# A change to a kernel

A Trainium2 kernel in raw Bass. Each change is traced through the code before it is run; then its result is given, and at the end why.

## The inputs

From the reference program:

~~~python
kernel_name = 'mk_gps_d1_gnn_r8_82fce6'
~~~

The reference program's inputs, by name, type and shape:

~~~text
x: float32 [6250, 256]
src: int32 [106250]
dst: int32 [106250]
edge_attr_16: float32 [106250, 16]
L0_gnn_W1: float32 [256, 256]
L0_gnn_att_src1: float32 [8, 32]
L0_gnn_att_dst1: float32 [8, 32]
L0_gnn_W_e1: float32 [16, 256]
L0_gnn_att_e1: float32 [8, 32]
L0_gnn_b1: float32 [256]
L0_gnn_W2: float32 [256, 256]
L0_gnn_att_src2: float32 [8, 32]
L0_gnn_att_dst2: float32 [8, 32]
L0_gnn_W_e2: float32 [16, 256]
L0_gnn_att_e2: float32 [8, 32]
L0_gnn_b2: float32 [256]
L0_mix_W_qkv: float32 [256, 768]
L0_mix_b_qkv: float32 [768]
L0_mix_W_out: float32 [256, 256]
L0_mix_b_out: float32 [256]
L0_ffn_router_w1: float32 [256, 128]
L0_ffn_router_b1: float32 [128]
L0_ffn_router_w2: float32 [128, 6]
L0_ffn_router_b2: float32 [6]
L0_ffn_expert_w1: float32 [6, 256, 256]
L0_ffn_expert_b1: float32 [6, 256]
L0_ffn_expert_w2: float32 [6, 256, 256]
L0_ffn_expert_b2: float32 [6, 256]
L0_ffn_expert_w3: float32 [6, 256, 256]
L0_ffn_expert_b3: float32 [6, 256]
~~~

## The kernel

This version passes the check below. Parts that the changes do not touch are left out, as marked.

~~~python
from contextlib import ExitStack
import numpy as np
import concourse.bass as bass
from concourse import mybir
F32 = mybir.dt.float32
BF16 = mybir.dt.bfloat16
I32 = mybir.dt.int32
U32 = mybir.dt.uint32
ALU = mybir.AluOpType
ACT = mybir.ActivationFunctionType
AX = mybir.AxisListType
P = 128
N = 6250
E = 106250
F = 256
H = 8
C = F // H
D_EDGE = 16
NEXP = 6
NB = 50
NP = NB * P
GT = P // H
NG = -(-E // (P * GT))
T = NG * GT
EP = T * P
ROW = F + 2 * H
NPC = 3 * H
TW = F + H + NPC // 2
L = 2 * T
NFIX = -(-T // P)
# ... lines 31 to 37 left out
TH = (N - NEXP) // P + NEXP
# ... lines 39 to 49 left out
def build(nc, x, src_t, dst_t, dst_g, first_row, last_row, fix_t, fix_next, edge_b, W1, W2, att, we, cols, Wqkv, bqkv, Wout, rw1, rb1, rw2, rb2, ew1, eb1, ew2, eb2, ew3, eb3, out):
    with ExitStack() as top:
        def sb(name, shape, dt=F32, ctx=top):
            return ctx.enter_context(nc.sbuf_tensor(name, shape, dt))
# ... lines 54 to 57 left out
        table = [nc.dram_tensor(f"table{l}", (NP + l * NFIX * P, TW), F32).ap() for l in range(2)]
        node = nc.dram_tensor("node", (NP + NFIX * P, MW), F32).ap()
        rel_rows = nc.dram_tensor("rel_rows", (T, P), BF16).ap()
        marks = nc.dram_tensor("marks", (NG, GT, H, 2 * WIN), BF16).ap()
        turned_x = nc.dram_tensor("turned_x", (NCH, P, 2, CH), F32).ap()
        squares = nc.dram_tensor("squares", (NP, F), F32).ap()
        base = nc.dram_tensor("base", (NP, F), F32).ap()
        ident = sb("ident", [P, P])
        acc = sb("acc", [P, 2, NP])
# ... lines 67 to 73 stand in the diff
        islast = sb("islast", [P, T])
        first_sb = sb("first_sb", [1, T], I32)
        row_iota = sb("row_iota", [P, P])
        pcolf = sb("pcolf", [P, 1])
        pfar = sb("pfar", [P, 1])
        block_sb = sb("block_sb", [1, T], I32)
        fix_rows = sb("fix_rows", [P, NFIX], I32)
        fix_put = sb("fix_put", [P, NFIX], I32)
        hsel = sb("hsel", [P, 2, P])
        wext = sb("wext", [P, 2, 2, ROW])
        wedge = sb("wedge", [P, 2, H, H])
        gbias = sb("gbias", [P, 2, 2])
        wkq = sb("wkq", [P, 2, 2 * F])
        bkq = sb("bkq", [P, 2 * F])
# ... lines 88 to 94 stand in the diff
        negm = sb("negm", [P, NB])
        colw = sb("colw", [P, NB, 2])
        kx = sb("kx", [P, 2, F])
        ksums = sb("ksums", [P, 6])
        qs = sb("qs", [P, 4, NB])
        first(nc, sb, pb, sem, locals())
        for layer in range(2):
            edges(nc, sb, pb, sem, locals())
            if layer == 0:
                join(nc, sb, pb, sem, locals())
        mid = nc.dram_tensor("mid", (NP, MW), F32).ap()
# ... lines 106 to 111 left out
        who = sb("who", [P, TT], I32)
        owner = sb("owner", [1, TT + 6], I32)
        dispatch(nc, sb, pb, sem, locals())
        experts(nc, sb, pb, sem, locals())
def pieces_of(eng, row, high, rest):
    exact, parts = row[..., F + H:ROW], row[..., F + H:TW].bitcast(BF16)
# ... lines 118 to 120 left out
    eng.drain()
    eng.tensor_copy(parts[..., H:2 * H], rest)
    eng.tensor_copy(parts[..., 0:H], high)
    eng.drain()
# ... lines 125 to 131 stand in the diff
    x, table, turned_x, marks, rel_rows = v["x"], v["table"][0], v["turned_x"], v["marks"], v["rel_rows"]
    NGQ = NG // 4
    with ExitStack() as ctx:
        def tmp(name, shape, dt=F32):
            return sb("t_" + name, shape, dt, ctx)
# ... lines 137 to 142 left out
        row = tmp("row", [P, RR, 2, TW])
# ... lines 144 to 151 left out
        cols = tmp("cols", [P, 8])
# ... lines 153 to 262 left out
        def _(vec):
# ... lines 264 to 290 left out
            def distances():
# ... lines 292 to 301 left out
                nc.vector.scalar_tensor_tensor(fixf[:, 1], fixf[:, 2], float(NP), fixf[:, 1], ALU.add, ALU.mult)
# ... lines 303 to 306 left out
                nc.vector.tensor_tensor(rel[:], dst_sb[:], first_b[:], ALU.subtract).then_inc(s["rel"], 1)
                nc.vector.tensor_tensor(islast[:], dst_sb[:], last_b[:], ALU.is_equal)
            def limits():
                nc.vector.memset(begins[:], 1.0)
                vec.drain()
                nc.vector.tensor_tensor(begins[:, 1:L:2], first_b[:], last_b[:], ALU.not_equal)
                nc.vector.tensor_tensor(begins[:, 2:L:2], first_b[:, 1:T], last_b[:, 0:T - 1], ALU.not_equal)
# ... lines 314 to 320 stand in the diff
                nc.vector.memset(mk[:, :, 1, P:P + 1], 0.0)
                nc.vector.tensor_tensor(mk[:, :, 1, 1:P], dg[:, :, 1:P], dg[:, :, 0:P - 1], ALU.is_equal)
                vec.drain()
# ... lines 324 to 327 left out
            def edge_scores():
                for l, j in ((0, 0), (1, 3)):
                    nc.vector.tensor_tensor(prod[:, 0, :], we[:, l, :], att[:, j, :], ALU.mult)
                    vec.drain()
                    nc.vector.tensor_reduce(we_h[:, l, :], prod[:, 0, :].rearrange("p (h c) -> p h c", c=C), AX.X, ALU.add)
# ... lines 333 to 377 left out
            pieces = {4: distances, 5: limits, 6: limits_of_sums, 7: group_marks, 9: second_scores, 10: edge_scores,
# ... lines 379 to 412 left out
        def _(act):
# ... lines 414 to 426 left out
            def rows(n):
# ... lines 428 to 446 left out
        def _(pe):
# ... lines 448 to 467 left out
            def distances():
                pe.wait_ge(s["rel"], 1)
# ... lines 470 to 481 left out
            def products():
# ... lines 483 to 489 left out
                for a in range(2):
                    for b in range(2):
                        last = nc.tensor.matmul(late[0][:, F + a:F + a + 1], wo[:, b, a * P:a * P + P], cols[:, 6 + b:7 + b],
# ... lines 493 to 503 left out
                    products()
            row_products(NCH - 1)
def edges(nc, sb, pb, sem, v):
# ... lines 507 to 524 stand in the diff
        hot = tmp("hot", [P, RH, 4, P])
        hotT = tmp("hotT", [P, 4, 2, 4, P], BF16)
        relb = tmp("relb", [P, 2, GT, P], BF16)
        mark = tmp("mark", [P, 2, 2, WIN], BF16)
        xT = tmp("xT", [P, 2, 2, P])
        xr = tmp("xr", [P, 2, F])
        if layer == 0:
            xc = tmp("xc", [P, F])
# ... lines 533 to 539 stand in the diff
            kcols = tmp("kcols", [P, NB, 4])
            inv = tmp("inv", [P, 2])
        else:
# ... lines 543 to 559 stand in the diff
        turned_al = ps_al[:, NPC * GT:NPC * GT + P]
# ... lines 561 to 571 stand in the diff
        s_on = sem(f"e{layer}_on", ctx)
        ctx.callback(clear_semaphores, nc, [*s.values(), s_on])
        block = ctx.enter_context(nc.Block())
        @block.sync
        def _(sp):
            def fetch(g, q, i):
                sp.wait_ge(s["scores"], g + 1)
                sp.dma_start(relb[:, q], v["rel_rows"][bass.ds(g * GT, GT), :].unsqueeze(0).broadcast_to((P, GT, P))
                             ).then_inc(s[f"rel{q}"], 16)
                sp.dma_start(eattr[:, q], v["edge_b"][:, bass.ds(g * 2, 2), :]).then_inc(s[f"eattr{q}"], 16)
            def fetch_marks(g, q):
                if not isinstance(g, int) or g >= 2:
                    sp.wait_ge(s["prob"], g - 1)
                sp.dma_start(mark[:, q], marks[bass.ds(g, 1)].rearrange("a k h e -> (a k h) e").rearrange("p (m e) -> p m e", m=2)
# ... lines 586 to 590 left out
            for g in range(4):
                step(g, g % 2, g // 2)
                if g == 0:
                    sp.dma_start(dst_score[:], table[0:NP, F + H:TW].rearrange("(b p) f -> p b f", p=P)).then_inc(s["pieces"], 16)
            for i in range(2, NG // 2):
                for q in range(2):
                    step(2 * i + q, q, i)
            fetch_marks(NG - 1, 1)
# ... lines 599 to 614 stand in the diff
                slot = (4 * g + r) % RH
                if 4 * g + r >= RH:
                    vec.wait_ge(s["sum"], 8 * g + 2 * r)
# ... lines 618 to 626 stand in the diff
                    else:
                        vec.wait_ge(s["scores"], g + 2)
                for far, number in enumerate((v["pcolf"], v["pfar"])):
                    op = nc.vector.tensor_scalar(hotT[:, r, far], relb[:, q, 4 * r:4 * r + 4, :], number[:, 0:1], None,
                                                 ALU.is_equal)
                op.then_inc(s["hotT"], 1)
            def message(g, q, k):
                if k == 0:
                    vec.wait_ge(s["probT"], g + 1)
                if k % 2 == 0:
# ... lines 637 to 653 stand in the diff
                    vec.drain()
                nc.vector.scalar_tensor_tensor(lr[:], al[:], 0.2, al[:], ALU.mult, ALU.max).then_inc(s["leaky"], 1)
            def highest(g, q, i):
                vec.wait_ge(s[f"mark{q}"], 16 * i + 16)
                vec.wait_ge(s["turned"], g + 1)
                nc.vector.tensor_tensor_scan(peak[:], mark[:, q, 0, 0:P], turned_al, -BIG, ALU.add, ALU.max)
                vec.drain()
            def less_highest(g, q):
                nc.vector.tensor_tensor_scan(seg[:, ::-1], mark[:, q, 0, 1:P + 1][:, ::-1], peak[:, ::-1], -BIG, ALU.add, ALU.max)
                vec.drain()
                nc.vector.tensor_tensor(less[:], turned_al, seg[:], ALU.subtract).then_inc(s["less"], 1)
                nc.vector.tensor_copy(ends[:, bass.ds(g, 1), :, 0:1].rearrange("p a b c -> p (a b c)"), seg[:, 0:P:P - 1])
# ... lines 666 to 670 left out
            def whole(g, q):
                nc.vector.tensor_tensor_scan(tot[:, ::-1], mark[:, q, 0, 1:P + 1][:, ::-1], run[q][:, ::-1], -BIG, ALU.add, ALU.max)
                vec.drain()
                nc.vector.tensor_copy(ends[:, bass.ds(g, 1), :, 1:2].rearrange("p a b c -> p (a b c)"), tot[:, 0:P:P - 1])
                nc.vector.tensor_single_scalar(run[q], tot[:], 1e-16, ALU.add)
# ... lines 676 to 679 left out
            def probability(g, q):
                if not isinstance(g, int) or g > 0:
                    vec.wait_ge(s["probT"], g)
                nc.vector.tensor_tensor(prob[:], ex[q], seg[:], ALU.mult).then_inc(s["prob"], 1)
# ... lines 684 to 690 stand in the diff
                nc.vector.tensor_single_scalar(k2s[:], k2s[:], EPS_DIV, ALU.add)
                vec.drain()
                nc.vector.reciprocal(inv[:, 0:1], k2s[:])
                vec.drain()
                nc.vector.tensor_tensor(inv[:, 1:2], inv[:, 0:1], rstd[:, bass.ds(g, 1)], ALU.mult).then_inc(s["inv"], 1)
            def keys_sums():
                vec.wait_ge(s["cols"], NB + 1)
                nc.vector.tensor_reduce(ksums[:, 0:4], kcols[:].rearrange("p g c -> p c g"), AX.X, ALU.add)
            def mixed(g, q, i):
# ... lines 700 to 705 left out
                nc.vector.scalar_tensor_tensor(base[:, q], ps_b[:, F:2 * F], qs[:, 3, bass.ds(g, 1)], base[:, q],
                                               ALU.mult, ALU.add).then_inc(s["base"], 1)
            def scales():
# ... lines 709 to 719 left out
                nc.vector.tensor_tensor(ksums[:, 0:2], ksums[:, 0:2], inv[:], ALU.mult).then_inc(s["kxs"], 1)
            def key_values():
                vec.wait_ge(s["kv"], 1)
                for a in range(2):
                    op = nc.vector.scalar_tensor_tensor(kvw[:, a, :], bvwk[:], ksums[:, a:a + 1], ps_b[:, a * F:a * F + F],
                                                        ALU.mult, ALU.add)
                op.then_inc(s["kvw"], 1)
            def step(g, q, i, softmax=True, ahead=True):
                n, p = g + 1, 1 - q
                block_too = not isinstance(g, int) or g < NB
                for k in range(GT):
                    message(g, q, k)
                    if layer == 0 and 0 < g <= NB:
                        if k == 5:
                            keys_centred(g - 1)
                        if k == 13:
# ... lines 736 to 774 stand in the diff
            whole(0, 0)
# ... lines 776 to 782 stand in the diff
                step(2 * i, 0, i)
                step(2 * i + 1, 1, i)
            step(NG - 2, 0, NG // 2 - 1, ahead=False)
            step(NG - 1, 1, NG // 2 - 1, softmax=False, ahead=False)
            if layer == 0:
                keys_sums()
        @block.scalar
        def _(act):
            first = [act.alloc_register(f"e{layer}_act{k}") for k in range(GT)]
            def exps(g, q):
                act.wait_ge(s["less"], g + 1)
                nc.scalar.activation(ex[q], less[:], ACT.Exp).then_inc(s["ex"], 1)
            def windows(g, k, at):
                pair = 8 * g + k // 2
                act.wait_ge(s["sum"], pair + 9)
                for e in range(2):
                    act.wait_ge(s["window"], 16 * g + k + e + 1)
                    nc.scalar.activation(acc[:, :, bass.ds(at[k + e], P)], ps_sum[pair % 3][:, e], ACT.Copy).then_inc(s["window"], 1)
# ... lines 801 to 803 left out
            def fetch_block(g, q, i):
                if not isinstance(g, int) or g >= 2:
                    act.wait_ge(s["kq" if layer == 0 else "base"], g - 1 if layer == 0 else g)
                    if layer == 0:
                        act.wait_ge(s["xc"], g)
                act.dma_start(xT[:, q], turned_x[bass.ds(i, 1), :, :, q * P:q * P + P].rearrange("a p b n -> (a p) b n")
                             ).then_inc(s[f"xT{q}"], 16)
                act.dma_start(xr[:, q], x[bass.ds(g * P, P), :]).then_inc(s[f"x{q}"], 16)
                if layer == 1:
                    act.dma_start(q2[:, q], squares[bass.ds(g * P, P), :]).then_inc(s[f"q2{q}"], 16)
            def store_block(g, q):
                if layer == 0:
                    act.wait_ge(s["q2"], g + 1)
                    act.dma_start(squares[bass.ds(g * P, P), :], q2[:, q]).then_inc(s[f"qo{q}"], 16)
                else:
                    act.wait_ge(s["base"], g + 2)
                    act.dma_start(base_rows[bass.ds(g * P, P), :], base[:, q]).then_inc(s[f"bo{q}"], 16)
            def rows_centred(g, q, i):
                act.wait_ge(s[f"x{q}"], 16 * i + 16)
                act.wait_ge(s["kx"], g + 1)
                nc.scalar.activation(xc[:], xr[:, q], ACT.Identity, bias=negm[:, bass.ds(g, 1)]).then_inc(s["xc"], 1)
            def columns(g):
                act.wait_ge(s["kx"], g + 2)
                nc.scalar.activation(kcols[:, bass.ds(g, 1), :].rearrange("p a b -> p (a b)"), ps_a[:, 0:4], ACT.Copy
                                     ).then_inc(s["cols"], 1)
            def block_squares(g, q, i):
                act.wait_ge(s["kqc"], g + 1)
                nc.scalar.activation(k2[:], kq[:, F:2 * F], ACT.Square, accum_out=k2s[:]).then_inc(s["k2"], 1)
                if not isinstance(g, int) or g >= 2:
# ... lines 833 to 839 stand in the diff
                nc.scalar.activation(k4[:], k2[:], ACT.Square, scale=inv[:, 0:1]).then_inc(s["k2r"], 1)
            def squares_turned(g):
                act.wait_ge(s["q2T"], g + 1)
                nc.scalar.activation(q2T[:], ps_a[:, 0:2 * P].rearrange("p (a n) -> p a n", a=2), ACT.Copy).then_inc(s["q2c"], 1)
            def step(g, q, i, softmax=True):
                act.reg_load(first, first_sb[0:1, bass.ds(g * GT, GT)])
                at = [act.snap(first[k], min_val=0, max_val=N) for k in range(GT)]
                block_too = not isinstance(g, int) or g < NB
                for k in range(GT):
                    if k % 2 == 0:
                        windows(g, k, at)
                    if layer == 0:
# ... lines 852 to 861 left out
                    else:
                        if k == 7 and 0 < g <= NB:
                            store_block(g - 1, 1 - q)
                        if k == 11 and block_too:
# ... lines 866 to 881 stand in the diff
                step(2 * i, 0, i)
                step(2 * i + 1, 1, i)
            for g in range(NG - 4, NG - 1):
                step(g, g % 2, g // 2)
            step(NG - 1, 1, NG // 2 - 1, softmax=False)
            if layer == 0:
                act.wait_ge(s["kx"], NB + 1)
                nc.scalar.activation(kx[:], ps_b[:].rearrange("p (a f) -> p a f", a=2), ACT.Copy)
            for q in range(2):
                act.wait_ge(s[("qo" if layer == 0 else "bo") + str(q)], 16 * NB // 2)
        @block.tensor
        def _(pe):
            at_block = [pe.alloc_register(f"e{layer}_pe{k}") for k in range(GT)]
            def scores(g, q, r, i):
                if r == 0:
                    if not isinstance(g, int) or g > 0:
                        pe.wait_ge(s["less"], g)
                    pe.wait_ge(s["pieces"], 16)
                    pe.wait_ge(s[f"eattr{q}"], 16 * i + 16)
                    for a in range(2):
                        nc.tensor.matmul(parts_al[:, H * a:H * a + H, 0:H], eattr[:, q, a, :],
                                         wedge[:, layer], start=(a == 0), stop=False,
                                         skip_group_check=True)
                    pe.reg_load(at_block, v["block_sb"][0:1, bass.ds(g * GT, GT)])
                pe.wait_ge(s["hotT"], 4 * g + r + 1)
                for k in range(4):
                    m = 4 * r + k
                    b = pe.snap(at_block[m], min_val=0, max_val=N // P)
                    for far in range(2):
                        op = nc.tensor.matmul(parts_al[:, m, :], hotT[:, r, far, k, :],
                                              pieces[:, bass.ds(b + far, 1), :].rearrange("p a c -> p (a c)"), start=False,
                                              stop=(r == 3 and k == 3 and far == 1), skip_group_check=True)
                op.then_inc(s["scores" if r == 3 else "part"], 1)
            def turn_alpha(g):
                pe.wait_ge(s["leaky"], g + 1)
                nc.tensor.transpose(turned_al, lr[:], ident[:]).then_inc(s["turned"], 1)
            def turn_prob(g, q):
                pe.wait_ge(s["prob"], g + 1)
# ... lines 920 to 926 stand in the diff
                        op = nc.tensor.matmul(ps_sum[pair % 3][:, e, a], msg[:, (16 * g + k + e) % RM, a * P:a * P + P],
                                              hot[:, (4 * g + k // 4) % RH, (k + e) % 4], start=(e == 0 and a == 0), stop=True,
                                              skip_group_check=True)
                op.then_inc(s["sum"], 1)
            def keys(g, q, i):
                pe.wait_ge(s[f"xT{q}"], 16 * i + 16)
                if g > 0:
                    pe.wait_ge(s["kqc"], g)
                    pe.wait_ge(s["cols"], g)
                for a in range(2):
                    op = nc.tensor.matmul(ps_a[:], xT[:, q, a, :], wkq[:, a, :], start=(a == 0), stop=(a == 1))
                op.then_inc(s["kq"], 1)
            def key_sums(g):
                pe.wait_ge(s["xc"], g + 2)
                pe.wait_ge(s["k2r"], g + 1)
                pe.wait_ge(s["kqc"], min(g + 2, NB))
# ... lines 943 to 950 left out
                op.then_inc(s["kx"], 1)
            def turn_squares(g, q, i):
                pe.wait_ge(s[f"q2{q}"], 16 * i + 16)
# ... lines 954 to 957 left out
            def mix(g, q, i):
# ... lines 959 to 964 left out
                for a in range(2):
                    op = nc.tensor.matmul(ps_b[:, F:2 * F], q2T[:, a, :], kvw[:, a, :], start=(a == 0), stop=(a == 1),
                                          skip_group_check=True)
                op.then_inc(s["mix"], 1)
            def step(g, q, i, softmax=True, ahead=True):
                n, p, m, j = g + 1, 1 - q, g + 2, i + 1
                block_too = not isinstance(g, int) or g < NB
                for k in range(GT):
                    if k % 2 == 1:
                        totals(g, k - 1)
                    if layer == 0:
# ... lines 976 to 978 left out
                            keys(g, q, i)
                    elif block_too:
                        if k == 5:
# ... lines 982 to 993 stand in the diff
            pe.sem_inc(s["sum"], 8)
            pe.sem_inc(s["scores"], 2)
            if layer == 0:
                pe.sem_inc(s["cols"], 1)
                pe.wait_ge(s["xc"], 1)
                for a in range(2):
                    op = nc.tensor.matmul(ps_b[:, a * F:a * F + F], ident[:], xc[:], start=(a == 0), stop=False, skip_group_check=True)
                op.then_inc(s["kx"], 1)
            else:
                pe.sem_inc(s["q2c"], 1)
                pe.sem_inc(s["base"], 1)
                pe.wait_ge(s["kxs"], 1)
                for b in range(2):
                    for a in range(2):
                        op = nc.tensor.transpose(ps_a[:, b * F + a * P:b * F + a * P + P], kxs[:, a, b * P:b * P + P], ident[:])
                op.then_inc(s["kxT"], 1)
            ahead_of_all(0, 4)
            turn_alpha(0)
            if layer == 1:
                pe.wait_ge(s["kxc"], 1)
                for a in range(2):
                    for b in range(2):
                        op = nc.tensor.matmul(ps_b[:, a * F:a * F + F], kxT[:, b, a * P:a * P + P], vw[:, b, :],
                                              start=(b == 0), stop=(b == 1))
# ... lines 1018 to 1023 stand in the diff
            step(1, 1, 0)
            for i in range(1, NG // 2 - 1):
                step(2 * i, 0, i)
                step(2 * i + 1, 1, i)
            step(NG - 2, 0, NG // 2 - 1, ahead=False)
            step(NG - 1, 1, NG // 2 - 1, softmax=False, ahead=False)
# ... lines 1030 to 1041 stand in the diff
        top = tmp("top", [H, L])
        ex, weight = fwd, mx
        inv = tmp("inv", [H, T])
        a = tmp("a", [P, L])
        b = tmp("b", [P, 2, L])
# ... lines 1047 to 1049 left out
        row = tmp("row", [P, RR, 2, TW])
        fix = tmp("fix", [P, NFIX, TW])
# ... lines 1052 to 1074 left out
        def _(pool):
            ksums, qs, cst = v["ksums"], v["qs"], v["cst"]
# ... lines 1077 to 1088 left out
            for f in range(NFIX):
                n = min(P, T - f * P)
                pool.wait_ge(s["fixs"], 1 + (f == NFIX - 1))
                nc.gpsimd.indirect_dma_start(
                    out=result, out_offset=bass.IndirectOffsetOnAxis(ap=fix_put[0:n, f:f + 1], axis=0),
                    in_=fix[0:n, f, :], in_offset=None).then_inc(s["put"], 16)
            pool.wait_ge(s["put"], 16 * NFIX)
        @block.tensor
        def _(pe):
# ... lines 1098 to 1117 left out
            pe.sem_inc(s["row"], 2)
# ... lines 1119 to 1135 left out
            pe.wait_ge(s["inv"], 1)
# ... lines 1137 to 1142 left out
            for f in range(NFIX):
# ... lines 1144 to 1146 left out
                slot, k = divmod(f % 4, 2)
# ... lines 1148 to 1155 left out
        def _(act):
# ... lines 1157 to 1170 left out
            def rows(n, q, i):
# ... lines 1172 to 1181 left out
            act.sem_inc(s["on"], 1)
            act.sem_inc(s["rowc"], 2)
# ... lines 1184 to 1188 left out
            act.wait_ge(s["less"], 1)
# ... lines 1190 to 1192 left out
            rows(NCH - 1, 0, ROUNDS)
# ... lines 1194 to 1197 left out
            for f in range(NFIX):
                n = min(P, T - f * P)
                slot, k = divmod(f % 4, 2)
                act.wait_ge(s["fix"], f + 1)
# ... lines 1202 to 1207 stand in the diff
            nc.vector.tensor_tensor_scan(top[:, ::-1], sep[0:H, 1:L + 1][:, ::-1], fwd[:, ::-1], -BIG, ALU.add, ALU.max)
            vec.drain()
            nc.vector.tensor_tensor(top[:], mx[:], top[:], ALU.subtract).then_inc(s["less"], 1)
# ... lines 1211 to 1214 left out
            nc.vector.tensor_tensor(weight[:, 1:L:2], weight[:, 1:L:2], begins[0:H, 1:L:2], ALU.mult).then_inc(s["weight"], 1)
            vec.wait_ge(s["weight"], 1)
            nc.vector.tensor_tensor_scan(fwd[:], same[0:H, 0:L], weight[:], 0.0, ALU.mult, ALU.add)
            vec.drain()
            nc.vector.tensor_single_scalar(inv[:], fwd[:, 0:L:2], 1e-16, ALU.add)
            vec.drain()
            nc.vector.reciprocal(inv[:], inv[:]).then_inc(s["inv"], 1)
            for half in range(2):
# ... lines 1223 to 1229 left out
                nc.vector.tensor_tensor_scan(b[:, half], same[:, 0:L], a[:], 0.0, ALU.mult, ALU.add)
# ... lines 1231 to 1240 left out
            vec.wait_ge(s["fixc"], NFIX)
            pieces_of(nc.vector, fix[0:n, f], fix_high[0:n, f], fix_rest[0:n, f]).then_inc(s["fixs"], 1)
def last_join(nc, sb, pb, sem, v):
# ... lines 1244 to 1250 stand in the diff
    SHARED = 12
    FIXED = [("fix", j) for j in range(-(-NFIX // 2))]
    ORDER = [("row", c) for c in range(AT)] + FIXED + [("row", c) for c in range(AT, NCH)]
    NS = len(ORDER)
    KEEP = NEXP + 1
# ... lines 1256 to 1261 stand in the diff
        top = tmp("top", [H, L])
        ex, weight, inv = fwd, mx, sm[:, 0:T]
        a = tmp("a", [P, L])
        b = tmp("b", [P, 2, L])
# ... lines 1266 to 1274 left out
        at_i = tmp("at_i", [P, NFIX], I32)
        at = tmp("at", [P, 3, NFIX])
# ... lines 1277 to 1309 left out
        def _(sp):
            def fetch(c):
# ... lines 1312 to 1314 left out
                sp.dma_start(row[:, c % RX, :, F:2 * F], base[c * CH:c * CH + CH, :].rearrange("(b p) f -> p b f", p=P)
                             ).then_inc(s[f"part{c % RX}"], 16)
# ... lines 1317 to 1328 left out
        def _(pool):
            for f in range(NFIX):
                n = min(P, T - f * P)
                nc.gpsimd.indirect_dma_start(
                    out=fix[0:n, f, F:2 * F], out_offset=None, in_=base,
                    in_offset=bass.IndirectOffsetOnAxis(ap=fix_rows[0:n, f:f + 1], axis=0)).then_inc(s["fix_part"], 16)
# ... lines 1335 to 1343 left out
            for m in range(NS):
                kind, c = ORDER[m]
                pool.wait_ge(s["rowc"], m + 1)
                if kind == "row":
                    pool.wait_ge(s[f"part{c % RX}"], 16 * (c // RX) + 16)
                else:
                    pool.wait_ge(s["fix_part"], 16 * NFIX)
                rows = place(m)
                nc.gpsimd.tensor_tensor(rows[:, :, 0:F], rows[:, :, 0:F], rows[:, :, F:2 * F], ALU.add).then_inc(s["sum"], 1)
# ... lines 1353 to 1356 left out
        def _(pe):
# ... lines 1358 to 1366 left out
            def spread(j):
# ... lines 1368 to 1374 left out
                else:
                    pe.wait_ge(s["inv"], 1)
# ... lines 1377 to 1416 left out
            def logit(m):
# ... lines 1418 to 1422 left out
                for k in range(blocks):
                    at = (2 * c + k) * NEXP
# ... lines 1425 to 1455 left out
        def _(act):
# ... lines 1457 to 1475 left out
            def rows(m):
# ... lines 1477 to 1481 left out
                nc.scalar.activation(place(m)[:, :, 0:F], ps_row[0:n, 0:blocks * F].rearrange("p (k f) -> p k f", k=blocks),
                                     ACT.Copy).then_inc(s["rowc"], 1)
# ... lines 1484 to 1502 left out
            for m in range(NS + 4):
# ... lines 1504 to 1507 left out
                if m == 0:
                    act.wait_ge(s["less"], 1)
# ... lines 1510 to 1522 left out
        def _(vec):
            def lanes_of_fixed():
                nc.vector.tensor_single_scalar(at_i[:], fix_put[:], P - 1, ALU.bitwise_and)
                vec.drain()
                nc.vector.tensor_copy(at[:, 0], at_i[:])
                nc.vector.tensor_copy(at[:, 1], fix_put[:])
                vec.drain()
                nc.vector.tensor_tensor(at[:, 2], at[:, 1], at[:, 0], ALU.subtract)
                vec.drain()
                nc.vector.tensor_single_scalar(at[:, 1], at[:, 2], 1.0 / P, ALU.mult)
                nc.vector.memset(of_fix[:], 1.0)
                vec.drain()
                for f in range(NFIX):
# ... lines 1536 to 1541 stand in the diff
                nc.vector.tensor_tensor_scan(top[:, ::-1], sep[0:H, 1:L + 1][:, ::-1], fwd[:, ::-1], -BIG, ALU.add, ALU.max)
                vec.drain()
                nc.vector.tensor_tensor(top[:], mx[:], top[:], ALU.subtract).then_inc(s["less"], 1)
            def weights():
# ... lines 1546 to 1549 left out
                nc.vector.tensor_tensor(weight[:, 1:L:2], weight[:, 1:L:2], begins[0:H, 1:L:2], ALU.mult).then_inc(s["weight"], 1)
            def denominators():
                vec.wait_ge(s["weight"], 1)
                nc.vector.tensor_tensor_scan(top[:], same[0:H, 0:L], weight[:], 0.0, ALU.mult, ALU.add)
                vec.drain()
            def inverses():
                nc.vector.tensor_single_scalar(inv, top[:, 0:L:2], 1e-16, ALU.add)
                vec.drain()
                nc.vector.reciprocal(inv, inv).then_inc(s["inv"], 1)
# ... lines 1559 to 1570 left out
            def whole():
# ... lines 1572 to 1578 left out
                vec.sem_inc(s["total"], 1)
# ... lines 1580 to 1590 left out
            def moments(m):
                n, blocks = lanes(m)
                vec.wait_ge(s["sum"], m + 1)
# ... lines 1594 to 1645 left out
def dispatch(nc, sb, pb, sem, v):
    row_iota, logits, node, fix, fix_put = v["row_iota"], v["logits"], v["node"], v["fix"], v["fix_put"]
    who, owner = v["who"], v["owner"]
    RING = 3
    NQ = -(-NR // 4)
    with ExitStack() as ctx:
        def tmp(name, shape, dt=F32):
            return sb("d_" + name, shape, dt, ctx)
        prob = tmp("prob", [P, NB, NEXP])
# ... lines 1655 to 1692 left out
        s_iota, s_less, s_ex, s_gap, s_e, s_sel, s_ps, s_hot, s_scaled, s_used, s_who, s_weight, s_stored, s_in, s_put = (
            sem("d_" + n, ctx) for n in ("iota", "less", "ex", "gap", "e", "sel", "ps", "hot", "scaled", "used", "who",
# ... lines 1695 to 1699 left out
        def _(sp):
# ... lines 1701 to 1704 left out
            sp.dma_start(node[0:NP].rearrange("(b p) f -> p b f", p=P)[:, :, 2 * F:MW], weight[:]).then_inc(s_stored, 16)
# ... lines 1706 to 1708 left out
        def _(pool):
# ... lines 1710 to 1714 left out
            for f in range(NFIX):
                n = min(P, T - f * P)
                nc.gpsimd.indirect_dma_start(
                    out=node, out_offset=bass.IndirectOffsetOnAxis(ap=fix_put[0:n, f:f + 1], axis=0),
                    in_=fix[0:n, f, :], in_offset=None).then_inc(s_put, 16)
            pool.wait_ge(s_put, 16 * NFIX)
        @block.scalar
        def _(act):
            act.wait_ge(s_less, 1)
            nc.scalar.activation(prob[:], logits[:], ACT.Exp).then_inc(s_ex, 1)
# ... lines 1725 to 1758 left out
        def _(vec):
# ... lines 1760 to 1858 left out
            for c in range(NQ):
                n, q, at = of_chunk(c), c % RING, 4 * c
# ... lines 1861 to 1889 left out
def experts(nc, sb, pb, sem, v):
# ... lines 1891 to 1895 left out
    with ExitStack() as ctx:
        def tmp(name, shape, dt=F32):
            return sb("x_" + name, shape, dt, ctx)
# ... lines 1899 to 1915 left out
        def _(sp):
            sp.wait_ge(s["on"], 1)
            for to, width in ((mid, MW), (out, F)):
                sp.dma_start(to[NP - P:NP, :], z[:, 0, 0:width]).then_inc(s["pad"], 16)
                sp.dma_start(to[N:NP - P, :], z[0:NP - P - N, 0, 0:width]).then_inc(s["pad"], 16)
        @block.gpsimd
        def _(pool):
            nc.gpsimd.memset(z[:, 0, :], 0.0).then_inc(s["on"], 1)
            def fetch(t, of):
# ... lines 1925 to 1927 left out
                nc.gpsimd.indirect_dma_start(
                    out=y[:, u, :], out_offset=None, in_=of,
                    in_offset=bass.IndirectOffsetOnAxis(ap=who[:, t:t + 1], axis=0)).then_inc(s[f"y{u}"], 16)
            def fetch_sums(t):
                nc.gpsimd.indirect_dma_start(
                    out=z[:, t - TH, :], out_offset=None, in_=mid,
                    in_offset=bass.IndirectOffsetOnAxis(ap=who[:, t:t + 1], axis=0)).then_inc(s[f"z{t - TH}"], 16)
            def store(t):
# ... lines 1936 to 1939 left out
                if t < TH:
                    nc.gpsimd.indirect_dma_start(
                        out=mid, out_offset=bass.IndirectOffsetOnAxis(ap=who[:, t:t + 1], axis=0),
                        in_=y[:, u, :], in_offset=None, bounds_check=N - 1, oob_is_err=False).then_inc(s[f"put{u}"], 16)
                else:
                    nc.gpsimd.indirect_dma_start(
                        out=out, out_offset=bass.IndirectOffsetOnAxis(ap=who[:, t:t + 1], axis=0),
                        in_=y[:, u, 0:F], in_offset=None, bounds_check=N - 1, oob_is_err=False).then_inc(s[f"put{u}"], 16)
# ... lines 1948 to 1961 left out
        def _(act):
            regs = [act.alloc_register(f"x_act{k}") for k in range(RY)]
            act.sem_inc(s["ytc"], 2)
            act.sem_inc(s["h1c"], 2)
# ... lines 1966 to 1984 left out
        def _(vec):
            regs = [vec.alloc_register(f"x_vec{k}") for k in range(RY + 3)]
            def weights(k, e):
                nc.vector.tensor_copy(w[:, k % 2].rearrange("p m a f -> p m (a f)"),
                                      ew[:, 0:2, bass.ds(e, 1)].rearrange("p m e a f -> p m (e a f)")).then_inc(s["w"], 1)
# ... lines 1990 to 2022 left out
            vec.sem_inc(s["h2c"], 2)
            vec.sem_inc(s["oc"], 2)
# ... lines 2025 to 2031 left out
        def _(pe):
# ... lines 2033 to 2078 left out
            pe.sem_inc(s["h1"], 2)
            pe.sem_inc(s["h2"], 2)
            pe.sem_inc(s["o"], 1)
# ... lines 2082 to 2111 left out
        for part in ("w1", "b1", "w2", "b2") + (("w3", "b3") if to == "e" else ()):
# ... lines 2113 to 2123 left out
~~~

## The check

Each version is built for the chip and then run in the instruction-level simulator with its race detector on. The run must end, and the outputs must be finite and agree with the reference within bounds. A version can fail by a data race, a semaphore race, a deadlock, NaN or inf, wrong values, a read of memory that it has not written, or a refusal by the build. The simulator fills memory that was never written with NaN and refuses most reads of bytes that still belong to an earlier tile.

## Change 1, to the kernel above

~~~diff
--- before.py
+++ after.py
@@ -67,7 +67,6 @@
         ends = sb("ends", [P, NG, 2, 2])
         begins = sb("begins", [P, L + 1], BF16)
         ends_sep = sb("ends_sep", [P, L + 1], BF16)
-        ends_same = sb("ends_same", [P, L + 1], BF16)
         parts = sb("parts", [P, T, 2, 2])
         src_sb = sb("src_sb", [P, T + GT], I32)
         rel = sb("rel", [P, T])
@@ -88,7 +87,6 @@
         vw = sb("vw", [P, 2, F])
         vwi = sb("vwi", [P, 2, F])
         bvwk = sb("bvwk", [P, F])
-        kvw = sb("kvw", [P, 2, F])
         cst = sb("cst", [P, 4])
         mvs = sb("mvs", [P, NB, 2])
         rstd = sb("rstd", [P, NB])
@@ -125,7 +123,7 @@
     return eng.tensor_tensor(parts[..., 2 * H:NPC], rest, parts[..., H:2 * H], ALU.subtract)
 def first(nc, sb, pb, sem, v):
     ident, wext, wedge, gbias, cst = v["ident"], v["wext"], v["wedge"], v["gbias"], v["cst"]
-    begins, ends_sep, ends_same = v["begins"], v["ends_sep"], v["ends_same"]
+    begins, ends_sep = v["begins"], v["ends_sep"]
     src_sb, rel, islast = v["src_sb"], v["rel"], v["islast"]
     row_iota, hsel, wkq, bkq, vw, vwi = (v[k] for k in ("row_iota", "hsel", "wkq", "bkq", "vw", "vwi"))
     mvs, rstd, negm, colw, bvwk = v["mvs"], v["rstd"], v["negm"], v["colw"], v["bvwk"]
@@ -314,7 +312,6 @@
                 vec.drain()
             def limits_of_sums():
                 nc.vector.tensor_single_scalar(ends_sep[:], begins[:], -BIG, ALU.mult)
-                nc.vector.tensor_scalar(ends_same[:], begins[:], -1.0, 1.0, ALU.mult, ALU.add)
             def group_marks():
                 vec.wait_ge(s["marks_in"], 16)
                 nc.vector.memset(mk[:, :, 1, 0:1], 0.0)
@@ -507,18 +504,19 @@
     layer = v["layer"]
     ident, acc, ends = v["ident"], v["acc"], v["ends"]
     x, marks, turned_x, squares, base_rows = v["x"], v["marks"], v["turned_x"], v["squares"], v["base"]
-    wkq, bkq, vw, vwi, kvw, bvwk = (v[k] for k in ("wkq", "bkq", "vw", "vwi", "kvw", "bvwk"))
+    wkq, bkq, vw, vwi, bvwk = (v[k] for k in ("wkq", "bkq", "vw", "vwi", "bvwk"))
     rstd, negm, colw, kx, ksums, qs = (v[k] for k in ("rstd", "negm", "colw", "kx", "ksums", "qs"))
     parts, src_sb, rel, islast = v["parts"], v["src_sb"], v["rel"], v["islast"]
     first_sb, row_iota, wedge = v["first_sb"], v["row_iota"], v["wedge"]
     table = v["table"][layer]
-    RM = 10
-    RH = 5
+    RM = 12
+    RH = 4
+    RT = 5 * GT // 2
     with ExitStack() as ctx:
         def tmp(name, shape, dt=F32):
             return sb(f"e{layer}_{name}", shape, dt, ctx)
-        idx = tmp("idx", [P, 2, GT], I32)
-        rows = [tmp(f"rows{q}", [P, GT, TW]) for q in range(2)]
+        idx = tmp("idx", [P, 3, GT], I32)
+        rows = tmp("rows", [P, RT, TW])
         dst_score = tmp("dst_score", [P, NB, NPC // 2])
         pieces = dst_score[:].bitcast(BF16)
         eattr = tmp("eattr", [P, 2, 2, P])
@@ -533,7 +531,6 @@
             kq = tmp("kq", [P, 2 * F])
             k2 = tmp("k2", [P, F])
             q2 = tmp("q2", [P, 2, F])
-            q4 = tmp("q4", [P, F])
             k2r = tmp("k2r", [P, F])
             k4 = tmp("k4", [P, F])
             k2s = tmp("k2s", [P, 1])
@@ -543,17 +540,16 @@
             q2 = tmp("q2", [P, 2, F])
             q2T = tmp("q2T", [P, 2, P])
             base = tmp("base", [P, 2, F])
-            kxs = tmp("kxs", [P, 2, F])
-            kxT = tmp("kxT", [P, 2, F])
+            kvw = tmp("kvw", [P, 2, F])
             inv = tmp("inv", [P, 2])
         al = tmp("al", [P, P])
-        lr = tmp("lr", [P, P])
         peak = tmp("peak", [P, P])
         seg = tmp("seg", [P, P])
-        less = tmp("less", [P, P])
-        tot = tmp("tot", [P, P])
-        prob = tmp("prob", [P, P])
+        lr = less = al
+        tot = prob = peak
         msg = tmp("msg", [P, RM, F])
+        if layer == 1:
+            kxs, kxT = msg[:, 0:2, :], msg[:, 2:4, :]
         ps_al = pb(f"e{layer}_ps_al", [P, 512], ctx)
         ps_pr = [pb(f"e{layer}_ps_pr{q}", [P, 512], ctx) for q in range(2)]
         parts_al = ps_al[:, 0:NPC * GT].rearrange("p (k x) -> p k x", k=GT)
@@ -561,11 +557,11 @@
         run, ex, iota = ([ps[:, P * c:P * c + P] for ps in ps_pr] for c in (0, 1, 3))
         ps_sum = [pb(f"e{layer}_ps_sum{q}", [P, 2, 2, P], ctx) for q in range(3)]
         ps_a, ps_b = (pb(f"e{layer}_ps_{n}", [P, 512], ctx) for n in "ab")
-        names = ("idx", "rows0", "rows1", "pieces", "eattr0", "eattr1", "rel0", "rel1", "hotT", "part",
+        names = ("idx", "rows0", "rows1", "rows2", "pieces", "eattr0", "eattr1", "rel0", "rel1", "hotT", "part",
                  "scores", "leaky", "turned", "less", "ex", "prob", "probT", "msg", "sum", "window", "taken",
                  "mark0", "mark1", "x0", "x1", "xT0", "xT1")
         if layer == 0:
-            names += ("kq", "kqc", "xc", "k2", "q2", "inv", "k2r", "kx", "cols", "qo0", "qo1")
+            names += ("kq", "kqc", "xc", "k2", "q2", "q4", "inv", "k2r", "kx", "cols", "qo0", "qo1")
         else:
             names += ("q20", "q21", "q2T", "q2c", "mix", "base", "bo0", "bo1", "kxs", "kxT", "kxc", "kv", "kvw")
         s = {n: sem(f"e{layer}_{n}", ctx) for n in names}
@@ -599,16 +595,15 @@
         @block.gpsimd
         def _(pool):
             pool.sem_inc(s_on, 1)
-            def gather(g, q):
+            def gather(g):
                 pool.wait_ge(s["idx"], g + 1)
                 for k in range(GT):
                     pool.wait_ge(s["msg"], 16 * g + k + 1)
                     nc.gpsimd.indirect_dma_start(
-                        out=rows[q][:, k, :], out_offset=None, in_=table[0:NP],
-                        in_offset=bass.IndirectOffsetOnAxis(ap=idx[:, q, k:k + 1], axis=0)).then_inc(s[f"rows{q}"], 16)
-            for i in range(0, NG // 2):
-                for q in range(2):
-                    gather(2 * i + q, q)
+                        out=rows[:, (16 * g + k) % RT, :], out_offset=None, in_=table[0:NP],
+                        in_offset=bass.IndirectOffsetOnAxis(ap=idx[:, g % 3, k:k + 1], axis=0)).then_inc(s[f"rows{g % 3}"], 16)
+            for g in range(NG):
+                gather(g)
         @block.vector
         def _(vec):
             def one_hots(g, r, c):
@@ -618,9 +613,10 @@
                 nc.vector.tensor_copy(hot[:, slot, :, P - 1:P], islast[:, bass.ds(g * GT + 4 * r, 4)].unsqueeze(2))
                 nc.vector.tensor_tensor(hot[:, slot, :, 0:P - 1], iota[c][:, 0:P - 1].unsqueeze(1).broadcast_to((P, 4, P - 1)),
                                         rel[:, bass.ds(g * GT + 4 * r, 4)].unsqueeze(2).broadcast_to((P, 4, P - 1)), ALU.is_equal)
-            def turned_hots(g, q, r, i):
+            def turned_hots(g, r):
+                q = g % 2
                 if r == 0:
-                    vec.wait_ge(s[f"rel{q}"], 16 * i + 16)
+                    vec.wait_ge(s[f"rel{q}"], 16 * (g // 2) + 16)
                 if g > 0:
                     if r < 3:
                         vec.wait_ge(s["part"], 3 * g - 2 + r)
@@ -637,17 +633,20 @@
                     vec.wait_ge(s["sum"], 8 * g + k // 2 + 9 - RM // 2)
                 nc.vector.tensor_tensor(
                     msg[:, (16 * g + k) % RM, :].rearrange("p (h c) -> p h c", c=C),
-                    rows[q][:, k, 0:F].rearrange("p (h c) -> p h c", c=C),
+                    rows[:, (16 * g + k) % RT, 0:F].rearrange("p (h c) -> p h c", c=C),
                     ps_pr[q][:, H * k:H * k + H].unsqueeze(2).broadcast_to((P, H, C)), ALU.mult).then_inc(s["msg"], 1)
-            def indices(g, q):
-                nc.vector.tensor_copy(idx[:, q, :], src_sb[:, bass.ds(g * GT, GT)]).then_inc(s["idx"], 1)
-            def leaky(g, q, i, more=True):
-                vec.wait_ge(s[f"rows{q}"], 256 * i + 256)
-                if more:
-                    indices(g + 2, q)
+            def indices(g):
+                nc.vector.tensor_copy(idx[:, g % 3, :], src_sb[:, bass.ds(g * GT, GT)]).then_inc(s["idx"], 1)
+            def leaky(g):
+                vec.wait_ge(s[f"rows{g % 3}"], 256 * (g // 3) + 256)
+                if g + 3 < NG:
+                    indices(g + 3)
                 vec.wait_ge(s["scores"], g + 3)
                 by_tile = al[:].rearrange("p (k h) -> p k h", h=H)
-                nc.vector.tensor_tensor(by_tile, parts_al[:, :, 0:H], rows[q][:, :, F:F + H], ALU.add)
+                at = 16 * g % RT
+                for k0, k1 in ((0, GT),) if at + GT <= RT else ((0, RT - at), (RT - at, GT)):
+                    slot = (at + k0) % RT
+                    nc.vector.tensor_tensor(by_tile[:, k0:k1], parts_al[:, k0:k1, 0:H], rows[:, slot:slot + k1 - k0, F:F + H], ALU.add)
                 vec.drain()
                 for j in range(1, 3):
                     nc.vector.tensor_tensor(by_tile, parts_al[:, :, j * H:j * H + H], by_tile, ALU.add)
@@ -684,7 +683,7 @@
             def keys_centred(g):
                 vec.wait_ge(s["kq"], g + 1)
                 if g > 0:
-                    vec.wait_ge(s["q2"], g)
+                    vec.wait_ge(s["q4"], g)
                 nc.vector.tensor_tensor(kq[:], ps_a[:], bkq[:], ALU.add).then_inc(s["kqc"], 1)
             def keys_scales(g):
                 vec.wait_ge(s["k2"], g + 1)
@@ -736,39 +735,39 @@
                             keys_scales(g - 1)
                     if layer == 1 and k == 5 and 0 < g <= NB:
                         mixed(g - 1, p, (g - 1) // 2)
-                    if k in (1, 5, 9):
-                        one_hots(g, {1: 1, 5: 2, 9: 3}[k], q)
+                    if k in (1, 4, 8):
+                        one_hots(g, {1: 1, 4: 2, 8: 3}[k], q)
                     if softmax and k == 13:
                         one_hots(n, 0, q)
-                    if ahead and k in (2, 3, 6, 14):
-                        turned_hots(g + 2, q, {2: 0, 3: 1, 6: 2, 14: 3}[k], i + 1)
-                    if softmax and k == 4:
-                        leaky(n, p, i if p == 1 else i + 1, more=ahead)
-                    if softmax and k == 8:
+                    if k in (10, 11, 14, 15) and g + 3 < NG:
+                        turned_hots(g + 3, {10: 0, 11: 1, 14: 2, 15: 3}[k])
+                    if k == 12 and ahead:
+                        leaky(g + 2)
+                    if softmax and k == 2:
                         highest(n, p, i if p == 1 else i + 1)
                         less_highest(n, p)
-                    if softmax and k == 10:
+                    if softmax and k == 5:
                         running(n, p)
-                    if softmax and k == 11:
+                    if softmax and k == 6:
                         whole(n, p)
-                    if softmax and k == 12:
+                    if softmax and k == 7:
                         inverse(p)
                         probability(n, p)
-            vec.sem_inc(s["msg"], 32)
+            vec.sem_inc(s["msg"], RT)
             vec.wait_ge(s_on, 1)
             for c in range(2):
                 nc.vector.tensor_copy(iota[c], row_iota[:])
             vec.drain()
-            indices(0, 0)
-            indices(1, 1)
+            for g in range(3):
+                indices(g)
             if layer == 0:
                 nc.vector.memset(xc[:], 0.0).then_inc(s["xc"], 1)
             else:
                 scales()
             one_hots(0, 0, 1)
             for r in range(4):
-                turned_hots(0, 0, r, 0)
-            leaky(0, 0, 0)
+                turned_hots(0, r)
+            leaky(0)
             highest(0, 0, 0)
             less_highest(0, 0)
             running(0, 0)
@@ -776,7 +775,10 @@
             inverse(0)
             probability(0, 0)
             for r in range(4):
-                turned_hots(1, 1, r, 0)
+                turned_hots(1, r)
+            leaky(1)
+            for r in range(4):
+                turned_hots(2, r)
             if layer == 1:
                 key_values()
             for i in range(0, NG // 2 - 1):
@@ -833,7 +835,7 @@
                     act.wait_ge(s[f"qo{q}"], 16 * i)
                 nc.scalar.activation(q2[:, q], kq[:, 0:F], ACT.Square, accum_out=qs[:, 0, bass.ds(g, 1)]).then_inc(s["q2"], 1)
                 act.wait_ge(s["q2"], g + 1)
-                nc.scalar.activation(q4[:], q2[:, q], ACT.Square, accum_out=qs[:, 1, bass.ds(g, 1)])
+                nc.scalar.activation(kq[:, 0:F], q2[:, q], ACT.Square, accum_out=qs[:, 1, bass.ds(g, 1)]).then_inc(s["q4"], 1)
             def keys_scaled(g):
                 act.wait_ge(s["inv"], g + 1)
                 nc.scalar.activation(k2r[:], k2[:], ACT.Copy, scale=inv[:, 1:2])
@@ -866,16 +868,17 @@
                             squares_turned(g)
                     if k == (12 if layer == 0 else 8) and g + 1 < NB:
                         fetch_block(g + 1, 1 - q, i + q)
-                    if softmax and k == 3:
-                        exps(g + 1, 1 - q)
+                    if k == 13 and g + 2 < NG:
+                        exps(g + 2, q)
             act.sem_inc(s["window"], 1)
             act.sem_inc(s["taken"], 3)
             act.sem_inc(s["ex"], 1)
             fetch_block(0, 0, 0)
             if layer == 1:
                 act.wait_ge(s["kxT"], 1)
-                nc.scalar.activation(kxT[:], ps_a[:].rearrange("p (b c) -> p b c", b=2), ACT.Copy).then_inc(s["kxc"], 1)
+                nc.scalar.activation(kxT, ps_a[:].rearrange("p (b c) -> p b c", b=2), ACT.Copy).then_inc(s["kxc"], 1)
             exps(0, 0)
+            exps(1, 1)
             step(0, 0, 0)
             step(1, 1, 0)
             for i in range(1, NG // 2 - 2):
@@ -920,7 +923,7 @@
                 nc.tensor.transpose(ps_pr[q][:, 0:P], prob[:], ident[:]).then_inc(s["probT"], 1)
             def totals(g, k):
                 pair = 8 * g + k // 2
-                pe.wait_ge(s["msg"], 16 * g + 32 + k + 2)
+                pe.wait_ge(s["msg"], 16 * g + RT + k + 2)
                 pe.wait_ge(s["taken"], pair + 1)
                 for e in range(2):
                     for a in range(2):
@@ -982,12 +985,12 @@
                             turn_squares(g, q, i)
                         if k == 15:
                             mix(g, q, i)
-                    if softmax and k == 4:
-                        turn_alpha(n)
-                    if softmax and k == 12:
+                    if ahead and k in (3, 4, 5, 6):
+                        scores(m, q, k - 3, j)
+                    if ahead and k == 12:
+                        turn_alpha(m)
+                    if softmax and k == 8:
                         turn_prob(n, p)
-                    if ahead and k in (9, 10, 11, 14):
-                        scores(m, q, {9: 0, 10: 1, 11: 2, 14: 3}[k], j)
             def ahead_of_all(g, rounds):
                 for r in range(rounds):
                     scores(g, g, r, 0)
@@ -1018,6 +1021,7 @@
                 op.then_inc(s["kv"], 1)
             turn_prob(0, 0)
             ahead_of_all(1, 4)
+            turn_alpha(1)
             if layer == 1:
                 pe.wait_ge(s["kvw"], 1)
             step(0, 0, 0)
@@ -1030,12 +1034,13 @@
 def join(nc, sb, pb, sem, v):
     acc, ends, parts = v["acc"], v["ends"], v["parts"]
     ident, hsel, wext, gbias, fix_put = v["ident"], v["hsel"], v["wext"], v["gbias"], v["fix_put"]
-    begins, sep, same = v["begins"], v["ends_sep"], v["ends_same"]
+    begins, sep = v["begins"], v["ends_sep"]
     result = v["table"][1]
     Q = L // 4
     with ExitStack() as ctx:
         def tmp(name, shape, dt=F32):
             return sb(f"j_{name}", shape, dt, ctx)
+        same = tmp("same", [P, L], BF16)
         mx = tmp("mx", [H, L])
         sm = tmp("sm", [H, L])
         fwd = tmp("fwd", [H, L])
@@ -1202,6 +1207,8 @@
                 nc.scalar.activation(fix[0:n, f, 0:ROW], ps_row[slot][k][0:n, 0:ROW], ACT.Copy).then_inc(s["fixc"], 1)
         @block.vector
         def _(vec):
+            nc.vector.tensor_scalar(same[:], begins[:, 0:L], -1.0, 1.0, ALU.mult, ALU.add)
+            vec.drain()
             vec.wait_ge(s["picked"], 4)
             nc.vector.tensor_tensor_scan(fwd[:], sep[0:H, 0:L], mx[:], -BIG, ALU.add, ALU.max)
             vec.drain()
@@ -1244,7 +1251,7 @@
     acc, ends, parts, fix, node, base = v["acc"], v["ends"], v["parts"], v["fix"], v["node"], v["base"]
     ident, hsel, gbias, row_iota, cst, logits = v["ident"], v["hsel"], v["gbias"], v["row_iota"], v["cst"], v["logits"]
     fix_rows, fix_put = v["fix_rows"], v["fix_put"]
-    begins, sep, same = v["begins"], v["ends_sep"], v["ends_same"]
+    begins, sep = v["begins"], v["ends_sep"]
     RX = 6
     Q = L // 4
     AT = 16
@@ -1256,6 +1263,7 @@
     with ExitStack() as ctx:
         def tmp(name, shape, dt=F32):
             return sb(f"l_{name}", shape, dt, ctx)
+        same = tmp("same", [P, L], BF16)
         mx = tmp("mx", [H, L])
         sm = tmp("sm", [H, L])
         fwd = tmp("fwd", [H, L])
@@ -1536,6 +1544,7 @@
                     nc.vector.tensor_scalar(in_lane[:, f, :], row_iota[:], at[:, 0, f:f + 1], None, ALU.is_equal)
                     nc.vector.tensor_scalar(in_block[:, f, :], row_iota[:, 0:NB], at[:, 1, f:f + 1], None, ALU.is_equal)
             def peaks():
+                nc.vector.tensor_scalar(same[:], begins[:, 0:L], -1.0, 1.0, ALU.mult, ALU.add)
                 vec.wait_ge(s["picked"], 4)
                 nc.vector.tensor_tensor_scan(fwd[:], sep[0:H, 0:L], mx[:], -BIG, ALU.add, ALU.max)
                 vec.drain()
~~~

### Trace

1. The hunks in order.
 - `ends_same` and `kvw` leave the top level. `kvw` becomes an `e1_` buffer, and `same` is rebuilt in `join` and `last_join`.
 - `RM` goes from 10 to 12, `RH` from 5 to 4, and `RT = 40` is new.
 - `idx` goes to three slots, and `rows` becomes one ring of 40 tiles with semaphores `rows0..2`.
 - `q4` the buffer goes and its dump becomes `kq[:, 0:F]`, with a new semaphore `q4`.
 - Aliases: `lr = less = al`, `tot = prob = peak`, and `kxs`, `kxT` on `msg`.
 - `gather`, `turned_hots`, `message`, `indices` and `leaky` are re-indexed.
 - The vector, scalar and tensor `step` schedules move, and the prologues gain `leaky(1)`, `turned_hots(2)`, `exps(1, 1)` and `turn_alpha(1)`.

2. Constants: NG = ceil(106250/2048) = 52, T = 832, GT = 16 and NB = 50. The last group is 51.

3. `same`: in `join` it is written on VectorE and followed by `vec.drain()`. In `last_join` the write comes before the wait and the first scan, and that scan plus a drain stand before the later scans that read `same`. This closes at those drains.

4. Can the `rows` ring be overwritten early? Slot (16g+k)%40 last held tile 16g+k-40. `vec.sem_inc(s["msg"], RT)` starts the count at 40, so that tile's message makes it 16g+k+1, which is exactly what `gather` waits for. For g=2, k=8 it is tile 40, slot 0, count 41, so message 0 is done. The ring is exact. `leaky` reads its columns earlier on the same queue. The split in `leaky` for g=2: at=32, giving slots 32..39 and then 0..7, which is correct.

5. Can two groups share increments of `rows{g%3}`? Group g+3 needs `idx >= g+4`, and `indices(g+3)` follows `wait_ge(rows{g%3}, 256*(g//3)+256)`. All 16 DMAs of g have landed by then, so neither the count nor the `idx` slot is shared.

6. The `msg` ring with RM=12: tile 16g+k-12 lies in pair 8g+k/2-6. `pe.sem_inc(s["sum"], 8)` makes the count after pair p equal p+9, so the needed value is 8g+k/2+3. The wait gives `8g + k//2 + 9 - 6`, the same. `totals` waits for `16g + RT + k + 2`, which is messages k and k+1. Both are right.

7. The aliases on `al`: does `leaky(g+2)` at k=12 overwrite `less(g+1)` before ScalarE read it? `running(g+1)` runs at k=5, and its lines are left out. If it consumes `ex` after a wait, the read is closed. For `peak`: `prob(g)` is read by `turn_prob(g)`, and `message(g, q, 0)` waits `probT >= g+1` before `highest(g+1)` at k=2 rewrites it. That closes it.

8. Does the new order hang? PE `scores(g+2)` at k=3 needs `less >= g+2`, produced by vector step g at k=2. That step needs `turned >= g+2`, from PE step g-1 at k=12. The hot tiles of g+2 were made in vector step g-1. In the prologue, `turned_hots(2, r)` waits `part` 4+r, given by `scores(1, r)`, and for r=3 `scores >= 4`. ScalarE waits at step g-1, k=13 for `less(g+1)`. PE may run on through three `ps_sum` banks meanwhile. No cycle appears.

9. `kxs` and `kxT` sit in `msg` slots 0..3. `key_values` waits `kv` before the first `message`, so PE has finished with both. `kq[:, 0:F]` is rewritten by `keys_centred`, which waits `q4 >= g`. That matches one increment per block.

10. The `hot` ring with RH=4: is the wait still right? `one_hots` has
 `slot = (4 * g + r) % RH`
 `vec.wait_ge(s["sum"], 8 * g + 2 * r)`
 and no hunk alters it. Let n=4g+r. With RH=5 the old owner n-5 ends with pair 2n-9, count 2n: the constant fitted exactly. With RH=4 the old owner n-4 ends with pair 2(n-4)+1 = 2n-7, count 2n+2. The wait is now two pairs short.

11. Do other waits cover the missing pairs? Take a middle step g.
 - r=1 at k=1 needs pair 8g-5. `message(g, q, 0)` waits `probT >= g+1`, from PE step g-1 at k=8, after `totals(g-1, 6)` at k=7, which is pair 8g-5. The Trainium skill's TensorE page says matmuls complete in program order, so this is covered.
 - r=2 at k=4 needs pair 8g-3. `highest(g+1)` at k=2 waits `turned >= g+2`, from PE k=12, after `totals(g-1, 10)`. Covered while `softmax` is true.
 - r=3 at k=8 needs pair 8g-1. `message(g, q, 8)` waits only for count 8g+7, pair 8g-2. In layer 1, `mixed(g-1)` at k=5 follows `mix` at PE k=15, which covers it if its hidden lines wait for `mix`. In layer 0 it depends on hidden lines.

12. The last step, g=51, has `softmax=False, ahead=False`, and `0 < g <= NB` is false. No `highest`, `running`, `leaky`, `mixed` or `keys_centred` runs.
 - r=2 after message 4: its own wait is 412 and the message wait is 8·51+2+3 = 413, so pair 404 is done. The write to `hot` slot (204+2)%4 = 2 conflicts with pair 405 = `totals(50, 10)`, which reads `hot[:, (200+2)%4, 2]` and `[.., 3]`: slot 2 too. `probT >= 52` covers only pair 403.
 - r=3 after message 8: its own wait is 414, the message wait is 415, so pair 406 is done. Pair 407 = `totals(50, 14)` reads slot (200+3)%4 = 3, indices 2 and 3, while VectorE rewrites slot 3.
 Neither pair is ordered before the write by any wait in that step. The engines are independent, so this is an unordered SBUF write against a PE read.

13. Could a wait kept from step 50 order it? In step 50, `ahead=False` drops `leaky(52)`, and `turned_hots` is barred by `g + 3 < NG`. `highest(51)` at k=2 waits for `turned` from PE step 49, and `message(50, 0, 14)` reaches count 410, pair 401. `probability(51)` waits `probT >= 51`. `one_hots(51, 0)` at step 50, k=13 needs pair 401; message 12 gives count 409, pair 400, so it is short as well unless `running` or its neighbours cover it. Nothing there reaches 405 or 407.

14. Space: five [P,128] or [P,256] buffers, the two BF16 rows and others go, while `rows` grows by 8 tiles of TW=276 words (8832 bytes) and `msg` by 2048 bytes. One hot slot returns 2048 bytes. Growth is small, and no refusal is shown.

15. Weighing: the re-indexed rings `rows`, `msg` and `idx` are exact and the aliases mostly closed. The `hot` ring shrank without its wait following. Mid-run many cases are covered by accident, but the last group of each layer has no cover for r=2 and r=3. The race detector should report VectorE's write to `hot` against PE's read, before any output is compared.

Verdict before the run: it fails with a data race (chance of passing: 6 in 100).

### Result

The version failed with a data race.

~~~text
RaceCondition: Single-core race (core 0)
WRITE(e0_hot) without proper synchronization with prior op READ(e0_hot) which is PE instruction #4111, but this WRITE is only synchronized with PE instructions through #4109.
Prior Instruction I-37304 :  PE Matmult out=[dt.float32@e0_ps_sum0_set+128:[[512, 128], [1, 128]]] in=[dt.float32@e0_hot_set+1280:[[2048, 128], [1, 128]], dt.float32@e0_msg_set+1664:[[3072, 128], [1, 128]]] start_tensor_calc=False stop_tensor_calc=True tile_size=(128, 128) tile_position=(0, 0) 
Current Instruction I-9801 : DVE TensorCopy wait:S[e0_sum]>=412 out=[dt.float32@e0_hot_set+1151:[[2048, 128], [128, 4]]] in=[dt.float32@islast_set+824:[[832, 128], [1, 4]]] 
~~~

## Trying a fix

Step 12 found it: `wait:S[e0_sum]>=412` on the `islast_set+824` copy is `one_hots(51, 2)`, and PE #4111 reads `e0_hot_set+1280` in pair 405, count 414. `RH = 4` set it off. The wait must follow `RH`: two more, for every r.

~~~diff
--- before.py
+++ after.py
@@ -610,5 +610,5 @@
                 slot = (4 * g + r) % RH
                 if 4 * g + r >= RH:
-                    vec.wait_ge(s["sum"], 8 * g + 2 * r)
+                    vec.wait_ge(s["sum"], 8 * g + 2 * r + 10 - 2 * RH)
                 nc.vector.tensor_copy(hot[:, slot, :, P - 1:P], islast[:, bass.ds(g * GT + 4 * r, 4)].unsqueeze(2))
                 nc.vector.tensor_tensor(hot[:, slot, :, 0:P - 1], iota[c][:, 0:P - 1].unsqueeze(1).broadcast_to((P, 4, P - 1)),
~~~

For n = 4g+r the wait becomes 2n+2, the count after the last pair that reads the old slot, in both layers. A hang is the new risk, but `message` at k = 2, 6, 10 and 14 already waits for these same four pairs, and little stands between. No memory is added. Layer 1 and the joins were not reached by the failing run, so a hidden fault there is the main doubt. Chance of passing: 80 in 100.

The patched version passed the check.

The pass confirms that the longer wait clears the reported race and that it builds and ends in both layers; the patched version was not run on a chip. The patch cures the fault. It keeps `RH = 4` and every other part of the change. It gives up only overlap that was unsafe or that `message` ends within two tiles. The run does not prove each hunk alone. The printed code shows no other place to mend.

## Why change 1 failed

A write to a reused slot must be ordered after the last pair that reads the slot's old owner, by its own wait or by a wait that stands before it. The code gives the count for its own wait: `pe.sem_inc(s["sum"], 8)` makes `sum` p+9 after pair p, and the old owner n-RH ends with pair 2(n-RH)+1. At `RH = 5` the printed wait was exactly this count, which protected the lines before the change.

The Trainium skill's overview says engines run in parallel and synchronize only through semaphores, so a chip could also let VectorE overwrite one-hots that a matmul still has to read (not run).

The trace in hindsight. The verdict was right. Steps 10 and 12 decided it. Step 14 is false in one point: "the two BF16 rows" go, but the diff removes only one from the top level, `ends_same`. The trace's second fault, r=3 against pair 407, is not in the patched version: its wait there is 408+6+2 = 416, the count after pair 407. Steps 7, 11 and 13 rested in part on left-out lines. Whether r=0 in step 50, which needs pair 401, was really uncovered stays open; the message does not name it, and the patched version waits for 410 there. In the simulator, the pass bears out what the trace found on the `rows`, `msg` and alias changes.

To carry over. When a ring's depth changes, recompute each wait that guards reuse of a slot, above all one whose constant holds the old depth without naming it. Test it also in the last step, where calls whose waits gave cover are switched off.
